# A change to a kernel

A Trainium2 kernel in raw Bass. Each change is traced through the code before it is run; then its result is given, and at the end why.

## The inputs

From the reference program:

~~~python
kernel_name = 'mk_hybrid_d2_jaxref_r8_b9fbe5'
~~~

The reference program's inputs, by name, type and shape:

~~~text
L0_attn_a_x: float32 [16, 256, 128]
L0_attn_a_ln_w: float32 [128]
L0_attn_a_ln_b: float32 [128]
L0_attn_a_w_qkv: float32 [128, 192]
L0_attn_a_w_out: float32 [64, 128]
L0_attn_b_Wg: float32 [128, 128]
L0_attn_b_Wc: float32 [128, 128]
L0_attn_b_w1: float32 [128, 128]
L0_attn_b_w2: float32 [128, 128]
L0_attn_b_w3: float32 [128, 128]
L0_attn_b_ln_w: float32 [128]
L0_attn_b_ffn_w: float32 [128]
L0_ffn_router_w: float32 [160, 128]
L0_ffn_expert_bias: float32 [160]
L0_ffn_w_gate: float32 [160, 64, 128]
L0_ffn_w_down: float32 [160, 128, 64]
L0_ffn_w_gate_shared: float32 [64, 128]
L0_ffn_w_down_shared: float32 [128, 64]
L1_attn_a_W_in: float32 [128, 512]
L1_attn_a_b_in: float32 [512]
L1_attn_a_conv_w: float32 [256, 1, 4]
L1_attn_a_conv_b: float32 [256]
L1_attn_a_A: float32 [256, 16]
L1_attn_a_C: float32 [256, 16]
L1_attn_a_Dp: float32 [256]
L1_attn_a_W_out: float32 [256, 128]
L1_attn_a_b_out: float32 [128]
L1_attn_b_wq: float32 [128, 128]
L1_attn_b_wk: float32 [128, 128]
L1_attn_b_wv: float32 [128, 128]
L1_attn_b_wo: float32 [128, 128]
L1_ffn_W_r: float32 [128, 128]
L1_ffn_W_k: float32 [128, 128]
L1_ffn_W_v: float32 [128, 128]
L1_ffn_mu_r: float32 [128]
L1_ffn_mu_k: float32 [128]
~~~

## The kernel

This version passes the check below. Parts that the changes do not touch are left out, as marked.

~~~python
from contextlib import ExitStack
import concourse.bass as bass
from concourse import mybir
F32 = mybir.dt.float32
BF16 = mybir.dt.bfloat16
I32 = mybir.dt.int32
ACT = mybir.ActivationFunctionType
ALU = mybir.AluOpType
AX = mybir.AxisListType
P = 128
D = 128
SEQ = 256
NSEQ = 16
TOK = NSEQ * SEQ
TILES = TOK // P
# ... lines 16 to 20 left out
DH = 8
SPLIT = 6 * DH
HROWS = 64
NEG = -1.0e30
# ... lines 25 to 27 left out
        self.sem = ctx.enter_context(nc.semaphore(name))
        self.per, self.steps, self.start = per, steps, start
    def at(self, run, i, c=None):
        return i * self.per + (self.start + run * self.steps * self.per + (self.per if c is None else c))
# ... lines 32 to 36 left out
def program(nc, a):
    ctx = ExitStack()
    with ctx:
        def sb(name, shape, dt=F32):
            return ctx.enter_context(nc.sbuf_tensor(name, shape, dt))
        signals = []
        def signal(name, per=1, steps=STEPS, start=START):
            s = Signal(nc, ctx, name, per, steps, start)
            signals.append(s)
            return s
        def semaphore(name):
            return ctx.enter_context(nc.semaphore(name))
        psum = ctx.enter_context(nc.psum_tensor("psum", [P, 8, 512], F32))
        X = sb("X", [P, TILES, D])
        ident = sb("ident", [P, P])
        identb = sb("identb", [P, P], BF16)
        mask_kq = sb("mask_kq", [P, P], BF16)
        mask_qk = sb("mask_qk", [P, P], BF16)
# ... lines 55 to 65 left out
        arena = sb("arena", [P, ARENA])
        used = [0]
        def view(shape, dt=F32, at=None):
            n = 1
            for k in shape[1:]:
                n *= k
            words = n if dt in (F32, I32) else (n + 1) // 2
            o = used[0] if at is None else at
            used[0] = o + words
            assert used[0] <= ARENA, used[0]
            v = arena[0:shape[0], o:o + words]
            if dt != F32:
                v = v.bitcast(dt)
            if len(shape) > 2:
                names = [f"d{k}" for k in range(len(shape) - 1)]
                v = v.rearrange("p (" + " ".join(names) + ") -> p " + " ".join(names),
                                **{m: k for m, k in zip(names[1:], shape[2:])})
            return v
# ... lines 84 to 96 left out
        def weight(name, shape, dt=F32, src=None):
# ... lines 98 to 104 left out
        for t, n in ((ident, "ident"), (identb, "identb"), (mask_kq, "mask_kq"), (mask_qk, "mask_qk")):
# ... lines 106 to 119 left out
        def inverse_deviations(pool, i, r, second=None):
# ... lines 121 to 123 left out
            pool.tensor_scalar(rstd[:], mv[:, :, 1], scale, offset, ALU.mult, ALU.add).then_inc(f_rstd.sem, 1)
# ... lines 125 to 169 left out
        def cos_vector(dve, layer):
# ... lines 171 to 173 left out
            def squares(s):
                dve.wait_ge(a_qkv.sem, a_qkv.at(0, s))
                dve.tensor_tensor(SQ, QKV[:, :, 0:128], QKV[:, :, 0:128], ALU.mult).then_inc(a_sq.sem, 1)
                dve.wait_ge(a_sq.sem, a_sq.at(0, s))
                dve.tensor_reduce(SS, SQ.rearrange("p t (h d) -> p t h d", d=DH), AX.X, ALU.add).then_inc(a_ss.sem, 1)
            def normal(s):
# ... lines 180 to 183 left out
                for k in range(2):
                    dve.tensor_tensor(
                        QN[:, k], QKV[:, :, 64 * k:64 * k + 64].rearrange("p t (h d) -> p t h d", d=DH),
                        RN[:, :, 8 * k:8 * k + 8].unsqueeze(3).broadcast_to([P, TPI, 8, DH]), ALU.mult).then_inc(link.sem, link.one())
# ... lines 188 to 198 left out
            def divide(i):
# ... lines 200 to 203 left out
                dve.tensor_tensor(OT, psum[:, 3, 0:256], REC, ALU.mult).then_inc(a_ot.sem, 1)
            def add(i):
                dve.wait_ge(a_y.sem, a_y.at(0, i))
                xs = X[:, bass.ds(i * TPI, TPI), :].rearrange("p t d -> p (t d)")
                dve.tensor_tensor(xs, psum[:, 0, :], xs, ALU.add).then_inc(a_x.sem, 1)
            def step(i, u, first=False, left=STEPS):
                if left >= 1:
                    normal(i + 1)
                if not first:
                    add(i - 1)
# ... lines 214 to 234 left out
            add(STEPS - 1)
            dve.wait_ge(a_x.sem, a_x.end(0))
        def psum_b16(bank):
            return psum[:, bank, :].bitcast(BF16).rearrange("p (c q) -> p c q", q=SEQ)
        def split3(dve, link, src, rest, parts, done, copied, run, i):
# ... lines 240 to 242 left out
            dve.tensor_tensor(rest, src, parts[:, :, 0, :], ALU.subtract).then_inc(link.sem, link.one())
# ... lines 244 to 246 left out
            dve.tensor_tensor(parts[:, :, 2, :], rest, parts[:, :, 1, :], ALU.subtract).then_inc(done.sem, 1)
# ... lines 248 to 331 left out
        def query_rows(dve, parts, rows, n, done):
            for part, u, k in ((0, 0, 3), (1, 3, 2), (2, 5, 1)):
                dve.tensor_copy(rows_of(rows, u, k), parts[:, :, part, :].unsqueeze(2).broadcast_to([P, n, k, DH])).then_inc(done.sem, 1)
# ... lines 335 to 337 left out
        def head_scores(pe, bank, kt, qt, k):
            pe.matmul(psum[:, bank, 0:256], kt[0:k, 0:128], qt[0:k, :], start=True, stop=False, skip_group_check=True)
            pe.matmul(psum[:, bank, 256:384], kt[0:k, 128:256], qt[0:k, 128:256], start=False, stop=False, skip_group_check=True)
        def diagonal_first(pe, bank, kt, qt, k):
            v = psum[:, bank, 0:384].rearrange("p (b q) -> p b q", q=P)
            pe.matmul(v[:, 0:3:2, :], kt[0:k, 0:128], qt[0:k, :].rearrange("k (b q) -> k b q", q=P), start=True, stop=True, skip_group_check=True)
            return pe.matmul(v[:, 1, :], kt[0:k, 128:256], qt[0:k, 128:256], start=True, stop=True, skip_group_check=True)
        def mask_scores(pe, bank):
            v = psum[:, bank, :].rearrange("p (a q) -> p a q", q=256)[:, :, 0:128]
            return pe.matmul(v, identb[:], mask_kq[:].unsqueeze(1).broadcast_to([P, 2, P]), start=False, stop=True, skip_group_check=True)
        def head_of(n, r):
            return 4 * r + (n + r + 1) % 4
        def weigh_values(pe, n, vp, pr, between=None):
            for half in range(2):
                for kt in range(2):
                    if between is not None and half + kt:
                        between()
                    for r in range(4):
                        lo, hi = (0, 256) if kt == 0 else (128, 256)
                        mm = pe.matmul(psum[32 * r:32 * r + 32, 3, 256 * half + lo:256 * half + hi],
# ... lines 358 to 360 left out
                                       skip_group_check=True, tile_position=(0, 32 * r))
            return mm
        def cos_tensor(pe, layer):
            pe.wait_ge(constants, 17)
            def project(s):
# ... lines 366 to 368 left out
                for j in range(TPI):
                    mm = pe.matmul(psum[:, 1 + j // 2, 192 * (j % 2):192 * (j % 2) + 192], XT[:, P * j:P * j + P],
                                   w_qkv[:], start=True, stop=True, skip_group_check=True)
                mm.then_inc(a_qkv_ps.sem, 1)
            def transposes(s):
                pe.wait_ge(a_qrows.sem, a_qrows.at(0, s))
                pe.wait_ge(a_krows.sem, a_krows.at(0, s))
                for b in range(2):
                    for k, rows in ((0, Qs), (1, Ks)):
# ... lines 378 to 380 left out
                        for c in range(4):
                            for t in range(2):
                                h = (2 * b + t) * 8 + 2 * c
                                mm = pe.transpose(psum_b16(1 + k)[:, c, P * t:P * t + P],
                                                  rows[:, h:h + 2, :].rearrange("p h k -> p (h k)"), identb[:])
                        mm.then_inc(a_tr.sem, 1)
            def scores(i, u, n):
# ... lines 388 to 391 left out
                for r in range(4):
                    b, h = head_of(n, r) // 8, head_of(n, r) % 8
                    c, lo = h // 2, HROWS * (h % 2)
                    head_scores(pe, 4 + r, KT[lo:lo + HROWS, u, b, c], QT[lo:lo + HROWS, u, b, c], SPLIT)
# ... lines 396 to 405 left out
            def output(i):
                pe.wait_ge(a_ot.sem, a_ot.at(0, i))
                for b in range(2):
                    for t in range(2):
                        mm = pe.matmul(psum[:, 0, P * (2 * b + t):P * (2 * b + t) + P], OT[:, P * t:P * t + P],
                                       w_out[:, b, :], start=True, stop=True, skip_group_check=True)
# ... lines 412 to 460 left out
        def front_stats(dve, i, r):
            link = Order(f_link, r, i)
            for j in range(TPI):
                dve.bn_stats(stats[:, j, :], X[:, bass.ds(i * TPI + j, 1), :].rearrange("p a d -> p (a d)")).then_inc(link.sem, link.one())
# ... lines 465 to 472 left out
        def front_scale(dve, i, r, saved=None, saved_run=0):
# ... lines 474 to 477 left out
            for j in range(TPI):
                dve.tensor_scalar(XN[:, j, :], X[:, bass.ds(i * TPI + j, 1), :].rearrange("p a d -> p (a d)"),
                                  mv[:, j, 0:1], rstd[:, j:j + 1], ALU.subtract, ALU.mult).then_inc(f_xn.sem, 1)
# ... lines 481 to 523 left out
        def glru_vector(dve, i, run, ahead, between):
            link = Order(g_link, 0, i)
            dve.wait_ge(g_beta.sem, g_beta.at(0, i))
            dve.tensor_tensor(BETA, psum[:, 2, :], BETA, ALU.mult).then_inc(link.sem, link.one())
# ... lines 528 to 530 left out
            for b in range(2):
                s = slice(SEQ * b, SEQ * b + SEQ)
                dve.tensor_tensor_scan(HX[:, s], KEEP[:, s], BETA[:, s], 0.0, ALU.mult, ALU.add).then_inc(g_hx.sem, 1)
# ... lines 534 to 537 left out
            dve.scalar_tensor_tensor(HN, HX, ffn_w[:, 0:1], RMS, ALU.mult, ALU.mult).then_inc(g_hn.sem, 1)
            between(1)
            dve.wait_ge(g_sig.sem, g_sig.at(0, i))
            dve.tensor_tensor(GATE, psum[:, 4, :], GATE, ALU.mult).then_inc(link.sem, link.one())
            dve.wait_ge(link.sem, link.so_far())
            dve.tensor_tensor(GATE, psum[:, 5, :], GATE, ALU.mult).then_inc(g_gate.sem, 1)
# ... lines 544 to 547 left out
            xs = X[:, TPI * i:TPI * i + TPI, :].rearrange("p t d -> p (t d)")
            dve.tensor_tensor(xs, psum[:, 6, :], xs, ALU.add).then_inc(link.sem, link.one())
# ... lines 550 to 568 left out
        def glru_tensor(pe, i, between):
# ... lines 570 to 584 left out
            for j in range(TPI):
                s = slice(P * j, P * j + P)
                pe.matmul(psum[:, 6, s], HX[:, s], ident[:], start=True, stop=False, skip_group_check=True)
                mm = pe.matmul(psum[:, 6, s], GATE[:, s], w2_t[:], start=False, stop=True, skip_group_check=True)
# ... lines 589 to 607 left out
        def ffn_vector(dve, layer):
            r, run = front_run(layer), earlier(layer)
            dve.memset(XS[:, :, 0:1], 0.0).then_inc(h_zero, 1)
            dve.tensor_scalar(one_minus_mu[:], mu[:], -1.0, 1.0, ALU.mult, ALU.add).then_inc(h_zero, 1)
            def step(i, left=STEPS):
                last = left == 0
                link = Order(h_link, run, i)
                for m in range(2):
                    dve.wait_ge(h_prev.sem, h_prev.at(run, i, m + 1))
                    dve.scalar_tensor_tensor(MIX[:, m], XS[:, :, 1:SEQ + 1], mu[:, m:m + 1], MIX[:, m],
                                             ALU.mult, ALU.add).then_inc(h_mix.sem, 1)
# ... lines 619 to 625 left out
                dve.tensor_tensor(KK, KK, KK, ALU.mult).then_inc(h_k.sem, 1)
                dve.wait_ge(h_v.sem, h_v.at(run, i))
                dve.wait_ge(h_r.sem, h_r.at(run, i))
                dve.tensor_tensor(R_, psum[:, 3, :], R_, ALU.mult).then_inc(h_mul.sem, 1)
                dve.wait_ge(h_mul.sem, h_mul.at(run, i))
                xs = X[:, bass.ds(i * TPI, TPI), :].rearrange("p t d -> p (t d)")
                dve.tensor_tensor(xs, R_, xs, ALU.add).then_inc(link.sem, link.one())
# ... lines 633 to 727 left out
        def mamba_vector(dve, layer):
# ... lines 729 to 746 left out
            def convolve(i):
# ... lines 748 to 750 left out
                for k in range(TAPS):
                    if k:
                        dve.wait_ge(m_conv.sem, m_conv.at(0, i, 2 * k))
                    for e in range(E2):
                        if k == 0:
                            ins = dve.tensor_scalar(XCS[:, e], XP[:, e, :, 0:SEQ], conv_w[:, e, 0:1], conv_b[:, e:e + 1], ALU.mult, ALU.add)
                        else:
                            ins = dve.scalar_tensor_tensor(XCS[:, e], XP[:, e, :, k:k + SEQ], conv_w[:, e, k:k + 1], XCS[:, e], ALU.mult, ALU.add)
# ... lines 759 to 764 left out
            with dve.Fori(0, STEPS) as i:
# ... lines 766 to 768 left out
                for e in range(E2):
                    dve.scalar_tensor_tensor(ym(e), XC[:, e, bass.ds(i * W, W)], m_d[:, e:e + 1], psum[:, 1 + e, :], ALU.mult, ALU.add).then_inc(m_ym.sem, 1)
                for e in range(E2):
                    dve.wait_ge(m_ym.sem, m_ym.at(0, i, e + 1))
                    dve.tensor_tensor(ym(e), ym(e), Z[:, e, bass.ds(i * W, W)], ALU.mult).then_inc(m_ym.sem, 1)
                xt = X[:, bass.ds(i * TPI, TPI), :]
                dve.tensor_tensor(xt, xt, m_bo[:].unsqueeze(1).broadcast_to([P, TPI, D]), ALU.add).then_inc(m_x.sem, 1)
                dve.wait_ge(m_x.sem, m_x.at(0, i, 1))
                dve.wait_ge(m_out.sem, m_out.at(0, i))
                xs = X[:, bass.ds(i * TPI, TPI), :].rearrange("p t d -> p (t d)")
                dve.tensor_tensor(xs, psum[:, 3, :], xs, ALU.add).then_inc(m_x.sem, 1)
# ... lines 780 to 800 left out
                for t in range(first, last):
                    if t == 0:
                        act.wait_ge(m_spread, 16 * HALF * (g + 1))
                        act.activation(H[:, g, 0:1], U[:, g, 0:1], ACT.Tanh).then_inc(m_h[g], 1)
                    else:
                        act.wait_ge(m_h[g], t)
                        act.activation(H[:, g, t:t + 1], U[:, g, t:t + 1], ACT.Tanh, bias=H[:, g, t - 1:t]).then_inc(m_h[g], 1)
            with act.Fori(0, STEPS // 2) as i:
                step(i)
            part = SEQ // (STEPS // 2)
            for k in range(STEPS // 2):
                step(STEPS // 2 + k)
                recur(0, part * k, part * k + part)
            recur(1, 0, SEQ)
        def mamba_sync(sp, layer):
            def spread(g):
                sp.wait_ge(m_u.sem, m_u.at(0, (g + 1) * STEPS // 2 - 1))
                if g:
                    sp.wait_ge(m_spread, 16 * HALF)
                for s in range(HALF):
                    sp.dma_start(U[STATE * s:STATE * s + STATE, g, :], U16[:, HALF * g + s, :]).then_inc(m_spread, 16)
            def collect(g):
                sp.wait_ge(m_h[g], SEQ)
                for s in range(HALF):
                    sp.dma_start(H16[:, HALF * g + s, :], H[STATE * s:STATE * s + STATE, g, :]).then_inc(m_gather, 16)
            spread(0)
            spread(1)
            collect(0)
            sp.wait_ge(m_gather, 16 * HALF)
            collect(1)
        def mamba_tensor(pe, layer):
            r = front_run(layer)
            with pe.Fori(0, STEPS) as i:
                front_tensor(pe, i, r)
                pe.wait_ge(f_xt.sem, f_xt.at(r, i))
                pe.wait_ge(m_xp.sem, m_xp.before(0, i))
                for e in range(2 * E2):
                    mm = pe.matmul(psum[:, 1 + e, :], w_in[:, e, :], XT[:], start=True, stop=True)
                mm.then_inc(m_in.sem, 1)
                pe.wait_ge(m_conv.sem, m_conv.at(0, i))
                pe.wait_ge(m_u.sem, m_u.before(0, i))
                for e in range(E2):
                    mm = pe.matmul(psum[0:STATE, 5, :], m_a[:, e, :], XCS[:, e].rearrange("p b q -> p (b q)"), start=(e == 0), stop=(e == E2 - 1))
                mm.then_inc(m_u_ps.sem, 1)
            def output(i):
                pe.wait_ge(m_ym.sem, m_ym.before(0, i))
                for e in range(E2):
                    mm = pe.matmul(psum[:, 1 + e, :], m_ct[:, e, :], H16[:, bass.ds(i * 2, 2), :].rearrange("p b q -> p (b q)"), start=True, stop=True)
                mm.then_inc(m_y_ps.sem, 1)
                pe.wait_ge(m_ym.sem, m_ym.at(0, i))
                pe.wait_ge(m_x.sem, m_x.before(0, i))
                for j in range(TPI):
                    s = slice(P * j, P * j + P)
                    for e in range(E2):
                        mm = pe.matmul(psum[:, 3, s], YM[:, e, s], m_wo[:, e, :], start=(e == 0), stop=(e == E2 - 1), skip_group_check=True)
                mm.then_inc(m_out.sem, 1)
            for g in range(2):
                pe.wait_ge(m_gather, 16 * HALF * (g + 1))
                with pe.Fori(g * STEPS // 2, (g + 1) * STEPS // 2) as i:
                    output(i)
        used[0] = 0
        NH = 16
        w_qkvt = weight("w_qkvt", [D, 3 * D])
        w_ot = weight("w_ot", [D, D])
        cos = weight("cos", [P, TPI, DH // 2])
        sin = weight("sin", [P, 2, TPI, DH // 2])
        MROW = SPLIT
        SCORE_K = SPLIT + 3
        QKV3 = view([P, 3, TPI, D])
        RT = view([P, 2, TPI, NH, DH])
        RU = view([P, 2, TPI, NH, DH])
        RL = view([P, 2 * TPI * NH, DH])
        RH = view([P, 2 * TPI * NH, 3, DH], BF16)
        QS2 = view([P, TPI * NH, HROWS], BF16)
        KS2 = view([P, TPI * NH, HROWS], BF16)
        QT2 = view([P, 2, 2, NH // 2, SEQ], BF16)
        KT2 = view([P, 2, 2, NH // 2, SEQ], BF16)
        VP2 = view([P, 2, TPI, NH, 32])
        PARTS = 4
        PR2 = view([P, PARTS, 3, 4, P])
# ... lines 881 to 886 stand in the diff
        r_qkv_ps = signal("r_qkv_ps", TPI)
        r_qkv = signal("r_qkv", TPI)
        r_split = signal("r_split")
        r_vp = signal("r_vp", 4)
        r_qrows = signal("r_qrows", 3)
        r_krows = signal("r_krows", 3)
        r_tr = signal("r_tr", 12)
        r_qt = signal("r_qt", 8, start=START + 8)
# ... lines 895 to 900 stand in the diff
        r_sel = signal("r_sel", 8)
        r_av = signal("r_av", 8, start=START + 8)
        r_rec = signal("r_rec", 2)
        r_ot = signal("r_ot", 2)
        r_y = signal("r_y")
        r_x = signal("r_x")
# ... lines 907 to 912 stand in the diff
                link = Order(r_link, 0, s)
                dve.wait_ge(r_qkv.sem, r_qkv.at(0, s))
                for k in range(2):
                    x = QKV3[:, k].rearrange("p t (h d) -> p t h d", d=DH // 2)
                    xh = QKV3[:, k].rearrange("p t (h u d) -> p t h u d", u=2, d=DH // 2)
                    c = cos[:].unsqueeze(2).broadcast_to([P, TPI, 2 * NH, DH // 2])
                    dve.tensor_tensor(RT[:, k].rearrange("p t h (u d) -> p t (h u) d", u=2), x, c, ALU.mult).then_inc(link.sem, link.one())
                    for h in range(2):
                        sn = sin[:, h].unsqueeze(2).broadcast_to([P, TPI, NH, DH // 2])
                        dve.tensor_tensor(RU[:, k, :, :, 4 * h:4 * h + 4], xh[:, :, :, 1 - h, :], sn, ALU.mult).then_inc(link.sem, link.one())
                dve.wait_ge(link.sem, link.so_far())
                dve.tensor_tensor(RT, RT, RU, ALU.add).then_inc(link.sem, link.one())
                dve.wait_ge(link.sem, link.so_far())
                split3(dve, link, RT.rearrange("p s t h d -> p (s t h) d"), RL, RH, r_split, r_krows, 0, s)
                dve.wait_ge(r_split.sem, r_split.at(0, s))
                dve.wait_ge(r_tr.sem, r_tr.before(0, s))
                query_rows(dve, RH[:, 0:TPI * NH], QS2, TPI * NH, r_qrows)
                link.close()
            def largest(s, heads):
# ... lines 932 to 946 stand in the diff
                dve.tensor_tensor(ML, ML, QS2[:, :, MROW + 1], ALU.subtract).then_inc(r_mrows.sem, 1)
                dve.wait_ge(r_mrows.sem, r_mrows.at(0, s, 4))
                dve.tensor_copy(QS2[:, :, MROW + 2], ML).then_inc(r_mrows.sem, 1)
            def divide(i, b):
                dve.wait_ge(r_av.sem, r_av.at(0, i, 4 * b + 4))
                dve.wait_ge(r_ot.sem, r_ot.at(0, i, b))
                dve.reciprocal(REC2, psum[:, 3, 256:512]).then_inc(r_rec.sem, 1)
                dve.wait_ge(r_rec.sem, r_rec.at(0, i, b + 1))
                dve.wait_ge(r_y.sem, r_y.before(0, i))
                dve.tensor_tensor(OT2[:, b], psum[:, 3, 0:256], REC2, ALU.mult).then_inc(r_ot.sem, 1)
            def keys(s, u):
                for k in range(4):
                    dve.wait_ge(r_tr.sem, r_tr.at(0, s, 2 * k + 2))
                    dve.wait_ge(r_sc.sem, r_sc.before(0, s - 1))
                    dve.tensor_copy(KT2[:, u, k // 2, 4 * (k % 2):4 * (k % 2) + 4], psum_b16(TURN_BANKS[2 * k + 1])).then_inc(r_kt.sem, 1)
            def add(i):
                dve.wait_ge(r_y.sem, r_y.at(0, i))
                xs = X[:, bass.ds(i * TPI, TPI), :].rearrange("p t d -> p (t d)")
                dve.tensor_tensor(xs, psum[:, 0, :], xs, ALU.add).then_inc(r_x.sem, 1)
            def step(i, u, first=False, left=STEPS):
                if left >= 1:
                    largest(i + 1, range(0, 8))
                if not first:
                    add(i - 1)
                if left >= 1:
                    largest(i + 1, range(8, 2 * NH))
                divide(i, 0)
                if left >= 1:
                    largest_rows(i + 1)
                if left >= 2:
                    turn(i + 2)
                divide(i, 1)
                if left >= 2:
                    keys(i + 2, u)
                if left >= 3:
                    front(i + 3)
            front(0)
            turn(0)
            front(1)
            keys(0, 0)
            largest(0, range(2 * NH))
            largest_rows(0)
            turn(1)
            front(2)
            keys(1, 1)
            step(0, 0, first=True)
            step(1, 1)
            with dve.Fori(1, STEPS // 2 - 2) as i2:
                for u in range(2):
                    step(i2 * 2 + u, u)
            for i in range(STEPS - 4, STEPS):
                step(i, i % 2, left=STEPS - 1 - i)
            add(STEPS - 1)
            dve.wait_ge(r_x.sem, r_x.end(0))
        def rope_scalar(act, layer):
            r = front_run(layer)
            def tokens(s):
                act.wait_ge(f_xt_ps.sem, f_xt_ps.at(r, s))
                act.wait_ge(r_qkv_ps.sem, r_qkv_ps.before(0, s))
                act.activation(XT[:], psum[:, 0, :], ACT.Copy).then_inc(f_xt.sem, 1)
            def projected(s, j):
                act.wait_ge(r_qkv_ps.sem, r_qkv_ps.at(0, s, j + 1))
                if j == 0:
                    act.wait_ge(r_split.sem, r_split.before(0, s))
                    act.wait_ge(r_vp.sem, r_vp.before(0, s))
                act.activation(QKV3[:, :, j, :], psum[:, max(0, j - 1), 0:384].rearrange("p (s c) -> p s c", s=3), ACT.Copy).then_inc(r_qkv.sem, 1)
            def rows(s):
                act.wait_ge(r_split.sem, r_split.at(0, s))
                act.wait_ge(r_tr.sem, r_tr.before(0, s))
                key_rows(act, RH[:, TPI * NH:], KS2, r_krows)
            def transposed(s, u, k):
                act.wait_ge(r_tr.sem, r_tr.at(0, s, k + 1))
                if k < 8:
                    b, hh = k // 4, k // 2 % 2
                    act.wait_ge(r_sc.sem, r_sc.before(0, s - 1))
                else:
                    b, hh = (k - 8) // 2, k % 2
                    act.wait_ge(r_s1.sem, r_s1.at(0, s))
                act.activation(QT2[:, u, b, 4 * hh:4 * hh + 4], psum_b16(TURN_BANKS[k]), ACT.Copy).then_inc(r_qt.sem, 1)
            def weigh(i, g):
                act.wait_ge(r_sc.sem, r_sc.at(0, i, g + 1))
                act.wait_ge(r_av.sem, r_av.at(0, i, g - PARTS + 1))
                act.activation(PR2[:, g % PARTS].rearrange("p b r q -> p r b q"), psum[:, 4:8, 0:384].rearrange("p r (b q) -> p r b q", q=P), ACT.Exp, scale=DH ** -0.5).then_inc(r_exp.sem, 1)
            def step(i, u, left=STEPS):
                weigh(i, 0)
                weigh(i, 1)
                weigh(i, 2)
                if left >= 2:
                    tokens(i + 2)
                weigh(i, 3)
                if left >= 2:
                    projected(i + 2, 0)
                weigh(i, 4)
                if left >= 2:
                    projected(i + 2, 1)
                weigh(i, 5)
                if left >= 2:
                    projected(i + 2, 2)
                    projected(i + 2, 3)
                weigh(i, 6)
                weigh(i, 7)
                if left >= 1:
                    transposed(i + 1, 1 - u, 8)
                    transposed(i + 1, 1 - u, 9)
                if left >= 1:
                    transposed(i + 1, 1 - u, 10)
                    transposed(i + 1, 1 - u, 11)
                if left >= 2:
                    rows(i + 2)
                    for k in range(0, 8, 2):
                        transposed(i + 2, u, k)
            tokens(0)
            for j in range(TPI):
                projected(0, j)
            rows(0)
            for k in range(0, 8, 2):
                transposed(0, 0, k)
            tokens(1)
            for j in range(TPI):
                projected(1, j)
            for k in range(8, 12):
                transposed(0, 0, k)
            rows(1)
            for k in range(0, 8, 2):
                transposed(1, 1, k)
            with act.Fori(0, STEPS // 2 - 2) as i2:
                for u in range(2):
                    step(i2 * 2 + u, u)
            for i in range(STEPS - 4, STEPS):
                step(i, i % 2, left=STEPS - 1 - i)
        def rope_gpsimd(pool, layer):
            r = front_run(layer)
# ... lines 1079 to 1087 stand in the diff
                pool.wait_ge(r_qkv.sem, r_qkv.at(0, s))
                pool.wait_ge(r_av.sem, r_av.before(0, s - 1))
                stand(pool)
                for n in range(4):
                    pool.tensor_copy(VP2[:, u, :, n:NH:4, DH * n:DH * n + DH],
                                     QKV3[:, 2].rearrange("p t (h d) -> p t h d", d=DH)[:, :, n:NH:4, :]).then_inc(r_vp.sem, 1)
            def causal(i):
                for g in range(8):
                    pool.wait_ge(r_exp.sem, r_exp.at(0, i, g + 1))
                    stand(pool)
                    diagonal = PR2[:, g % PARTS, 0:2].rearrange("p b r q -> p (b r) q")
                    pool.affine_select(diagonal, diagonal, [[0, 8], [1, P]], ALU.is_ge, 0.0, base=0,
                                       channel_multiplier=-1).then_inc(r_sel.sem, 1)
            norm(0)
            values(0, 0)
            norm(1)
            values(1, 1)
            norm(2)
            with pool.Fori(0, STEPS // 2 - 2) as i2:
                for u in range(2):
                    causal(i2 * 2 + u)
                    norm(i2 * 2 + u + 3)
                    values(i2 * 2 + u + 2, u)
            causal(STEPS - 4)
            norm(STEPS - 1)
            values(STEPS - 2, 0)
            causal(STEPS - 3)
            values(STEPS - 1, 1)
            causal(STEPS - 2)
# ... lines 1117 to 1123 stand in the diff
                elif j == 1:
                    pe.wait_ge(r_qkv.sem, r_qkv.at(0, s, 1))
                else:
                    pe.wait_ge(r_max.sem, r_max.before(0, s))
                    pe.wait_ge(r_qt.sem, r_qt.at(0, s - 1, 4))
                    pe.wait_ge(r_kt.sem, r_kt.at(0, s - 1))
                pe.matmul(psum[:, max(0, j - 1), 0:384], XT[:, P * j:P * j + P], w_qkvt[:], start=True, stop=True, skip_group_check=True).then_inc(r_qkv_ps.sem, 1)
            def transposes(s, k):
                if k == 0:
                    pe.wait_ge(r_qrows.sem, r_qrows.at(0, s))
                    pe.wait_ge(r_krows.sem, r_krows.at(0, s))
                if k == 8:
                    pe.wait_ge(r_mrows.sem, r_mrows.at(0, s))
                if k == 2:
                    pe.wait_ge(r_exp.sem, r_exp.before(0, s - 1))
                elif k == 7:
                    pe.wait_ge(r_kt.sem, r_kt.at(0, s, 1))
                elif k in (0, 1) or k > 5:
                    pe.wait_ge(r_qt.sem, r_qt.at(0, s, {0: 0, 1: 0, 6: 1}.get(k, max(4, k - 5))))
                if k == 8:
                    pe.wait_ge(r_kt.sem, r_kt.at(0, s))
                b, hh, rows = (k // 4, k // 2 % 2, (QS2, KS2)[k % 2]) if k < 8 else ((k - 8) // 2, k % 2, QS2)
                for c in range(4):
                    for t in range(2):
                        h = (2 * b + t) * NH + 8 * hh + 2 * c
                        mm = pe.transpose(psum_b16(TURN_BANKS[k])[:, c, P * t:P * t + P],
                                          rows[:, h:h + 2, :].rearrange("p h k -> p (h k)"), identb[:])
                mm.then_inc(r_tr.sem, 1)
            def head(t, u, b, h):
                return t[HROWS * (h % 2):HROWS * (h % 2) + HROWS, u, b, h // 2]
            def largest(s, u, heads):
                for m in heads:
                    b, h, bank = m // NH, m % NH, 1 + m % 2
                    if m == 0:
                        pe.wait_ge(r_qt.sem, r_qt.at(0, s, 4))
# ... lines 1159 to 1168 stand in the diff
                    pe.wait_ge(r_qt.sem, r_qt.at(0, i))
                    pe.wait_ge(r_kt.sem, r_kt.at(0, i))
                pe.wait_ge(r_exp.sem, r_exp.at(0, i, g))
                for rr in range(4):
                    mm = diagonal_first(pe, 4 + rr, head(KT2, u, b, head_of(n, rr)), head(QT2, u, b, head_of(n, rr)), SCORE_K)
                    if rr == 3:
                        mm.then_inc(r_sc.sem, 1)
                    if between is not None:
                        between()
            def values(i, u, g, between=None):
                b, n = g // 4, g % 4
                pe.wait_ge(r_sel.sem, r_sel.at(0, i, g + 1))
                if g == 0:
                    pe.wait_ge(r_vp.sem, r_vp.at(0, i))
                if n == 0:
                    pe.wait_ge(r_ot.sem, r_ot.at(0, i, b))
                weigh_values(pe, n, lambda kt, h: VP2[:, u, 2 * b + kt, h, :],
                             lambda kt, r: PR2[:, g % PARTS, 1, r, :] if kt else PR2[:, g % PARTS, 0:3:2, r, :], between).then_inc(r_av.sem, 1)
            def output(i):
                pe.wait_ge(r_ot.sem, r_ot.at(0, i))
                for j in range(TPI):
                    mm = pe.matmul(psum[:, 0, P * j:P * j + P], OT2[:, j // 2, P * (j % 2):P * (j % 2) + P], w_ot[:],
                                   start=True, stop=True, skip_group_check=True)
                mm.then_inc(r_y.sem, 1)
            def step(i, u, first=False, left=STEPS):
                heads = iter(range(2 * NH))
                def one():
                    largest(i + 1, 1 - u, [next(heads)])
                if left >= 1:
                    pe.wait_ge(r_qt.sem, r_qt.at(0, i + 1, 3))
                    pe.wait_ge(r_kt.sem, r_kt.at(0, i + 1, 3))
                scores(i, u, 0)
                some = one if left >= 1 else None
                scores(i, u, 1, some)
                for g in range(8):
                    between = one if g < 4 and left >= 1 else None
                    if g < 6:
                        scores(i, u, g + 2, some if g < 3 else None)
                    if g == 0 and not first:
                        output(i - 1)
                    if g == 1 and left >= 2:
                        pe.wait_ge(r_x.sem, r_x.before(0, i))
                        pe.wait_ge(r_qkv.sem, r_qkv.before(0, i + 2))
                        front_tensor(pe, i + 2, r)
                    if g in (2, 3) and left >= 2:
                        project(i + 2, g - 2)
                    if g == 4 and left >= 2:
                        project(i + 2, 2)
                        project(i + 2, 3)
                    if g in (6, 7) and left >= 1:
                        for k in range(2):
                            transposes(i + 1, 8 + 2 * (g - 6) + k)
                    if between is not None:
                        one()
                    values(i, u, g, between)
                if left >= 2:
                    for k in range(8):
                        transposes(i + 2, k)
            front_tensor(pe, 0, r)
            for j in range(TPI):
                project(0, j)
            pe.wait_ge(r_qkv.sem, r_qkv.at(0, 0))
            for k in range(8):
                transposes(0, k)
            front_tensor(pe, 1, r)
            project(1, 0)
            project(1, 1)
            largest(0, 0, range(2 * NH))
            project(1, 2)
            project(1, 3)
            pe.wait_ge(r_qkv.sem, r_qkv.at(0, 1))
            for k in range(8, 12):
                transposes(0, k)
            for k in range(8):
                transposes(1, k)
            step(0, 0, first=True)
            step(1, 1)
            with pe.Fori(1, STEPS // 2 - 2) as i2:
                for u in range(2):
                    step(i2 * 2 + u, u)
# ... lines 1249 to 1356 left out
        def route_stats(dve, run, h):
            for t in range(HTILES):
                dve.bn_stats(STATS[:, t, :], X[:, HTILES * h + t, :]).then_inc(e_stat.sem, 1)
# ... lines 1360 to 1369 left out
        def normalise(dve, run, i):
            for j in range(TPI):
# ... lines 1372 to 1375 left out
                dve.tensor_scalar(XNH[:, t], X[:, t, :], MV[:, t % HTILES, 0:1], RSTD[:, t % HTILES:t % HTILES + 1],
                                  ALU.subtract, ALU.mult).then_inc(e_xn.sem, 1)
        def route_vector(dve, run, i, last, between):
            dve.wait_ge(e_lg.sem, e_lg.at(run, i))
            dve.wait_ge(e_w.sem, e_w.before(run, i))
            for k in range(2):
                dve.tensor_tensor(PROB[:, 2 * k:2 * k + 2, :], psum[:, LOGITS[k], 0:2 * NE].rearrange("p (t c) -> p t c", t=2),
                                  e_bias[:].unsqueeze(1).broadcast_to([P, 2, NE]), ALU.add).then_inc(e_logit.sem, 1)
# ... lines 1384 to 1387 left out
            dve.tensor_tensor(HE, psum[:, 1, 0:TPI * INTER], SG, ALU.mult).then_inc(e_he.sem, 1)
# ... lines 1389 to 1395 left out
            dve.tensor_reduce(SUM[:], M8[:], AX.X, ALU.add).then_inc(link.sem, link.one())
# ... lines 1397 to 1399 left out
            dve.tensor_scalar(SUM[:], SUM[:], 1e-9, None, ALU.add).then_inc(link.sem, link.one())
# ... lines 1401 to 1404 left out
            dve.scalar_tensor_tensor(REST, REST, 0.0, PROB, ALU.is_lt, ALU.mult).then_inc(link.sem, link.one())
            dve.wait_ge(link.sem, link.so_far())
            dve.tensor_scalar(SUM[:], SUM[:], ROUTED_SCALE, None, ALU.mult).then_inc(link.sem, link.one())
            dve.wait_ge(link.sem, link.so_far())
            dve.tensor_tensor(REST, REST, SUM[:].unsqueeze(2).broadcast_to([P, TPI, NE]), ALU.mult).then_inc(link.sem, link.one())
            dve.wait_ge(link.sem, link.so_far())
            stand(dve)
            for j in range(TPI):
                dve.tensor_tensor_scan(PROB[:, j], ones_row[:], REST[:, j], 0.0, ALU.mult, ALU.add).then_inc(link.sem, link.one())
            dve.wait_ge(link.sem, link.so_far())
            dve.tensor_tensor(PROB, PROB, MASK[:, TPI * i:TPI * i + TPI, :], ALU.mult).then_inc(link.sem, link.one())
# ... lines 1416 to 1420 left out
            dve.tensor_tensor(WEIGHTS[:, TPI * i:TPI * i + TPI, :], C9[:, :, 0:TOPK], C9[:, :, 1:TOPK + 1], ALU.subtract).then_inc(e_w.sem, 1)
            between()
            dve.wait_ge(e_y.sem, e_y.at(run, i))
            xs = X[:, TPI * i:TPI * i + TPI, :].rearrange("p t d -> p (t d)")
            dve.tensor_tensor(xs, psum[:, 5, :], xs, ALU.add).then_inc(e_x.sem, 1)
# ... lines 1426 to 1431 left out
        def slots(dve, run, h):
# ... lines 1433 to 1436 left out
            dve.tensor_scalar(COUNT, COUNT, P - 1, None, ALU.add).then_inc(link.sem, link.one())
# ... lines 1438 to 1442 left out
            dve.tensor_tensor_scan(INCL, ones_row[:], NTILES, 0.0, ALU.mult, ALU.add).then_inc(link.sem, link.one())
            dve.wait_ge(link.sem, link.so_far())
            dve.tensor_tensor(FIRST, INCL, NTILES, ALU.subtract).then_inc(link.sem, link.one())
            for q in range(GROUP):
                ins = dve.scalar_tensor_tensor(JUNK2[:, q], INCL, slot_tile[:, q:q + 1], ones_row[:], ALU.is_le, ALU.mult, accum_out=EXPERT_COL[:, q:q + 1])
# ... lines 1448 to 1450 left out
            dve.tensor_scalar(FIRST, FIRST, float(P), None, ALU.mult).then_inc(link.sem, link.one())
# ... lines 1452 to 1455 left out
        def place(dve, run, t):
# ... lines 1457 to 1460 left out
            dve.scalar_tensor_tensor(SLOTM[:, j], psum[:, 7, 0:NE], 1.0, MASK[:, t, :], ALU.add, ALU.mult).then_inc(s_slotm.sem, 1)
# ... lines 1462 to 1466 left out
        def rows_of_slots(dve, run, i):
            dve.wait_ge(s_s8.sem, s_s8.at(run, TPI * i + TPI - 1))
            dve.tensor_scalar(SLOT[:], S8[:], -1.0, None, ALU.add).then_inc(s_slot.sem, 1)
# ... lines 1470 to 1484 left out
        def sum_rows(dve, t, run):
# ... lines 1486 to 1488 left out
            for k in range(TOPK):
                if k:
                    dve.wait_ge(g_sum.sem, g_sum.at(run, t, k))
                dve.scalar_tensor_tensor(X[:, t, :], GATHERED[:, j, k], WEIGHTS[:, t, k:k + 1], X[:, t, :], ALU.mult, ALU.add).then_inc(g_sum.sem, 1)
# ... lines 1493 to 1587 left out
        def route_tensor(pe, run, h, between):
# ... lines 1589 to 1595 left out
            for i in range(HSTEPS * h, HSTEPS * h + HSTEPS):
                pe.wait_ge(e_xt.sem, e_xt.at(run, i))
                pe.wait_ge(e_logit.sem, e_logit.before(run, i))
                for j in range(TPI):
                    o = psum[:, LOGITS[j // 2], NE * (j % 2):NE * (j % 2) + NE]
                    mm = pe.matmul(o, EXT[:, P * j:P * j + P], router_t[:], start=True, stop=True, skip_group_check=True)
                mm.then_inc(e_lg.sem, 1)
                pe.wait_ge(e_he.sem, e_he.before(run, i))
                for j in range(TPI):
                    mm = pe.matmul(psum[:, 1, INTER * j:INTER * j + INTER], EXT[:, P * j:P * j + P], sh_gate[:], start=True, stop=True, skip_group_check=True)
# ... lines 1606 to 1617 left out
                for j in range(TPI):
                    mm = pe.matmul(psum[:, 5, P * j:P * j + P], HT[:, P * j:P * j + P], sh_down[:], start=True, stop=True, skip_group_check=True)
                mm.then_inc(e_y.sem, 1)
        def count(pe, run, h):
# ... lines 1622 to 1626 left out
            pe.matmul(psum[:, 7, 0:NE], ident[:], FIRST, start=True, stop=True, skip_group_check=True)
            for q in range(GROUP):
                mm = pe.matmul(psum[0:1, 4, P * q:P * q + P], EXPERT_COL[:, q:q + 1], ident[:], start=True, stop=True, skip_group_check=True)
            mm.then_inc(o_row.sem, 1)
        def rank(pe, run, t):
            if t % HTILES:
                pe.wait_ge(s_slotm.sem, s_slotm.at(run, t - 1))
                pe.matmul(psum[:, 7, 0:NE], other_tokens[:], MASK[:, t - 1, :], start=False, stop=True, skip_group_check=True)
            pe.matmul(psum[:, 7, 0:NE], earlier_tokens[:], MASK[:, t, :], start=False, stop=True, skip_group_check=True).then_inc(s_a.sem, 1)
        def experts_tensor(pe, run, h):
# ... lines 1637 to 1643 left out
            def inner(g, p):
# ... lines 1645 to 1647 left out
                for q in range(GROUP):
                    o, lo = P * (q // 2), INTER * (q % 2)
                    mm = pe.matmul(psum[lo:lo + INTER, 2 + 5 * (p % 2), o:o + P], EWB[:, p, q, 0:INTER], XSBT[:, p, P * q:P * q + P],
                                   start=True, stop=True, skip_group_check=True, tile_position=(0, lo))
                mm.then_inc(c_h.sem, 1)
            def results(g, p):
                pe.wait_ge(c_he.sem, c_he.at(hr, g, p + 1))
                pe.wait_ge(c_ysb.sem, c_ysb.at(hr, g, p - 1))
                for q in range(GROUP):
                    c, lo = P * (q // 2), INTER * (q % 2)
                    mm = pe.matmul(psum[:, 3 + 2 * (p % 2) + q % 2, c:c + P], HEB[lo:lo + INTER, p % 2, c:c + P],
                                   EWB[lo:lo + INTER, p, q, INTER:EW], start=True, stop=True, skip_group_check=True, tile_position=(lo, 0))
# ... lines 1660 to 1799 left out
        def _(sp):
# ... lines 1801 to 1815 left out
            for h in range(2):
                sp.dma_start(slot_rows[h].rearrange("(p r) d -> p (r d)", p=P).rearrange("p (n z) -> p n z", z=512),
                             zeros[:].unsqueeze(1).broadcast_to([P, SLOT_TILES * D // 512, 512])).then_inc(cleared, 16)
# ... lines 1819 to 1824 left out
            sp.dma_start(a["out"].rearrange("(t p) d -> p t d", p=P), X[:]).then_inc(stored, 16)
# ... lines 1826 to 1841 left out
        def _(act):
            act.dma_start(X[:], a["x"].rearrange("(t p) d -> p t d", p=P)).then_inc(loaded, 16)
# ... lines 1844 to 1895 left out
def layout(inputs):
# ... lines 1897 to 1916 left out
    out["e_bias"] = contiguous(np.broadcast_to(w("expert_bias").reshape(1, experts), (P, experts)))
# ... lines 1918 to 1935 left out
    out["m_bo"] = contiguous(np.broadcast_to(w("b_out").reshape(1, D), (P, D)))
# ... lines 1937 to 1951 left out
    out["identb"] = np.eye(P, dtype=mybir.dt.np(BF16))
    later = np.arange(P)[:, None] > np.arange(P)[None, :]
    out["mask_kq"] = np.where(later, NEG, 0.0).astype(mybir.dt.np(BF16))
    out["mask_qk"] = np.where(later.T, NEG, 0.0).astype(mybir.dt.np(BF16))
# ... lines 1956 to 1969 left out
~~~

## The check

Each version is built for the chip and then run in the instruction-level simulator with its race detector on. The run must end, and the outputs must be finite and agree with the reference within bounds. A version can fail by a data race, a semaphore race, a deadlock, NaN or inf, wrong values, a read of memory that it has not written, or a refusal by the build. The simulator fills memory that was never written with NaN and refuses most reads of bytes that still belong to an earlier tile.

## Change 1, to the kernel above

~~~diff
--- before.py
+++ after.py
@@ -881,6 +881,8 @@
         REC2 = view([P, SEQ])
         OT2 = view([P, 2, SEQ])
         MX = view([P, TPI, NH])
+        LATER = view([P, 2 * P], BF16)
+        MASKED = view([P, 2, 3 * P], BF16)
         ML = view([P, TPI * NH])
         r_zero = semaphore("r_zero")
         r_link = signal("r_link", 10)
@@ -895,6 +897,7 @@
         r_kt = signal("r_kt", 4, start=START + 4)
         r_s1 = signal("r_s1", 2 * NH)
         r_max = signal("r_max", 4 * NH)
+        r_minus = signal("r_minus")
         r_mrows = signal("r_mrows", 5)
         r_sc = signal("r_sc", 8, start=START + 8)
         r_exp = signal("r_exp", 8, start=START + 8)
@@ -907,6 +910,7 @@
         TURN_BANKS = (1, 2, 4, 5, 6, 7, 1, 2, 1, 2, 1, 2)
         def rope_vector(dve, layer):
             r = front_run(layer)
+            dve.wait_ge(r_zero, 5)
             def front(s):
                 front_vector(dve, s, r)
             def turn(s):
@@ -932,15 +936,16 @@
                 for m in heads:
                     b, h, bank = m // NH, m % NH, 1 + m % 2
                     dve.wait_ge(r_s1.sem, r_s1.at(0, s, m + 1))
-                    dve.tensor_reduce(MX[:, 2 * b, h:h + 1], psum[:, bank, 0:128], AX.X, ALU.max, negate=True).then_inc(r_max.sem, 1)
-                    dve.tensor_reduce(MX[:, 2 * b + 1, h:h + 1], psum[:, bank, 128:384], AX.X, ALU.max, negate=True).then_inc(r_max.sem, 1)
+                    dve.tensor_tensor_reduce(MASKED[:, m % 2, 0:P], psum[:, bank, 0:128], LATER[:, P:], 1.0, NEG, ALU.add, ALU.max, MX[:, 2 * b, h:h + 1]).then_inc(r_max.sem, 1)
+                    dve.tensor_tensor_reduce(MASKED[:, m % 2, P:], psum[:, bank, 128:384], LATER, 1.0, NEG, ALU.add, ALU.max, MX[:, 2 * b + 1, h:h + 1]).then_inc(r_max.sem, 1)
             def largest_rows(s):
                 dve.wait_ge(r_max.sem, r_max.at(0, s))
-                m = MX.rearrange("p t h -> p (t h)")
                 dve.wait_ge(r_tr.sem, r_tr.at(0, s, 8))
-                dve.tensor_copy(QS2[:, :, MROW], m).then_inc(r_mrows.sem, 1)
+                dve.tensor_scalar(ML, MX.rearrange("p t h -> p (t h)"), -1.0, None, ALU.mult).then_inc(r_minus.sem, 1)
+                dve.wait_ge(r_minus.sem, r_minus.at(0, s))
+                dve.tensor_copy(QS2[:, :, MROW], ML).then_inc(r_mrows.sem, 1)
                 dve.wait_ge(r_mrows.sem, r_mrows.at(0, s, 1))
-                dve.tensor_tensor(ML, m, QS2[:, :, MROW], ALU.subtract).then_inc(r_mrows.sem, 1)
+                dve.tensor_tensor(ML, ML, QS2[:, :, MROW], ALU.subtract).then_inc(r_mrows.sem, 1)
                 dve.wait_ge(r_mrows.sem, r_mrows.at(0, s, 2))
                 dve.tensor_copy(QS2[:, :, MROW + 1], ML).then_inc(r_mrows.sem, 1)
                 dve.wait_ge(r_mrows.sem, r_mrows.at(0, s, 3))
@@ -1079,9 +1084,11 @@
             pool.memset(VP2, 0.0).then_inc(r_zero, 1)
             pool.memset(QS2, 0.0).then_inc(r_zero, 1)
             pool.memset(KS2, 0.0).then_inc(r_zero, 1)
-            pool.wait_ge(r_zero, 3)
+            pool.memset(LATER[:, 0:P], 0.0).then_inc(r_zero, 1)
+            pool.tensor_copy(LATER[:, P:], mask_qk[:]).then_inc(r_zero, 1)
+            pool.wait_ge(r_zero, 5)
             pool.memset(KS2[:, :, MROW:MROW + 3], 1.0).then_inc(r_zero, 1)
-            pool.wait_ge(r_zero, 4)
+            pool.wait_ge(r_zero, 6)
             def norm(s):
                 inverse_deviations(pool, s, r)
             def values(s, u):
@@ -1117,7 +1124,7 @@
             causal(STEPS - 1)
         def rope_tensor(pe, layer):
             r = front_run(layer)
-            pe.wait_ge(r_zero, 4)
+            pe.wait_ge(r_zero, 6)
             def project(s, j):
                 if j == 0:
                     pe.wait_ge(f_xt.sem, f_xt.at(r, s))
@@ -1159,10 +1166,8 @@
                         pe.wait_ge(r_kt.sem, r_kt.at(0, s))
                     pe.wait_ge(r_max.sem, r_max.at(0, s, 2 * (m - 1)))
                     q, kk = head(QT2, u, b, h), head(KT2, u, b, h)
-                    pe.matmul(psum[:, bank, 0:128], q[0:SPLIT, 0:128], kk[0:SPLIT, 0:128], start=True, stop=False, skip_group_check=True)
-                    pe.matmul(psum[:, bank, 128:384], q[0:SPLIT, 128:256], kk[0:SPLIT, :], start=False, stop=False, skip_group_check=True)
-                    v = psum[:, bank, 0:384].rearrange("p (a q) -> p a q", q=P)[:, 0:3:2, :]
-                    pe.matmul(v, identb[:], mask_qk[:].unsqueeze(1).broadcast_to([P, 2, P]), start=False, stop=True, skip_group_check=True).then_inc(r_s1.sem, 1)
+                    pe.matmul(psum[:, bank, 0:128], q[0:SPLIT, 0:128], kk[0:SPLIT, 0:128], start=True, stop=True, skip_group_check=True)
+                    pe.matmul(psum[:, bank, 128:384], q[0:SPLIT, 128:256], kk[0:SPLIT, :], start=True, stop=True, skip_group_check=True).then_inc(r_s1.sem, 1)
             def scores(i, u, g, between=None):
                 b, n = g // 4, g % 4
                 if g == 0:
~~~

### Trace

1. Diff, in order.
   - Arena: LATER [128,256] bf16 and MASKED [128,2,384] bf16 are added between MX and ML.
   - Signal r_minus (per 1) is added.
   - rope_vector gains `dve.wait_ge(r_zero, 5)`.
   - `largest`: two negated `tensor_reduce` become two `tensor_tensor_reduce` over banks 1 and 2, with LATER as second input, MASKED as output and MX as accumulator.
   - `largest_rows`: ML takes -MX first, and the copy and subtraction then use ML.
   - Pool: a LATER memset and a copy of mask_qk; r_zero goes from 3/4 to 5/6.
   - PE start wait goes from 4 to 6.
   - PE `largest`: the mask matmul goes, and both score matmuls are start and stop.

2. Space. LATER takes 256/2 = 128 words and MASKED 768/2 = 384 words, so 512 words or 2 KiB per partition. ARENA is in left-out lines, so the total against its assert cannot be formed; the growth is small. The `view` code bitcasts and splits the shapes correctly. The count of semaphores also grows by one, and its total is not shown.

3. Mask layout. Does the mask still cover the same columns? The removed matmul added mask_qk to columns 0:128 and 256:384 of the bank. Now head m, query tile 0 reads `psum[:, bank, 0:128]` with `LATER[:, P:]`, the copy of mask_qk. Query tile 1 reads 128:384 (256 wide) with all of LATER: zeros over 128:256, mask_qk over 256:384. Widths are 128/128 and 256/256, outputs 0:128 and 128:384 of MASKED. mask_qk is NEG where the key index exceeds the query index, the orientation of a bank with queries on partitions. The columns agree.

4. Operand legality. in0 is PSUM fp32, in1 is SBUF bf16, output and accumulator are SBUF, and all start at partition 0. The Trainium skill's PSUM page allows a VectorE instruction one tensor input from PSUM, and here there is exactly one. The arguments `1.0, NEG, ALU.add, ALU.max, MX[...]` read as scale, starting value, two operations, accumulator; the builder's signature is not printed. The accumulator MX is fp32, while only the throwaway MASKED is bf16. Even a maximum rounded through bf16 would cancel, since the same subtracted value enters numerator and denominator of each query's softmax.

5. Two start=True matmuls in one bank. Does the second spoil columns 0:128? The PSUM page says the first-matmul flag clears bits over the bank, not data. Nothing accumulates there afterwards: both matmuls overwrite disjoint columns, 0:128 and 128:384. All 384 columns read by VectorE are written. r_s1 now rides the second matmul, and matmuls complete in program order by the TensorE page, so it covers both. One increment per head remains, matching `signal("r_s1", 2 * NH)`.

6. Bank reuse. PE at m waits `r_max.at(0, s, 2 * (m - 1))`. At m=2 that is 2 increments: both reductions of head 0, the last user of bank 1. At m=31 it is 60: heads 0 to 29, which include the last user of bank 2. r_max is still incremented twice per head, 64 per step.

7. MASKED reuse: is the write by head m ordered after that of m-2 on the same engine? VectorE waits for r_s1 of m+1 counts, and PE issued head m only after r_max counted m-2's two increments. So the wait carries the older writes. At m=0 of step s the value is 64s-2 past START: head 30 of s-1 is done, and it held slot 0. At m=1 it is 64s: head 31 is done, and it held slot 1. The two writes of one head are disjoint. The slots are ordered at prologue, loop and tail alike, since the counts do not depend on the loop form.

8. MX. largest_rows waits `r_max.at(0, s)`, all 64 accumulators, before the new `tensor_scalar` reads them. The next `largest` overwrites MX: that follows `dve.wait_ge(r_minus.sem, r_minus.at(0, s))` on the same queue, so the read has finished. The older second reader of MX is gone.

9. ML: the new write comes earlier than the old one, ahead of the r_mrows waits. Could it overtake step s-1's last `dve.tensor_copy(QS2[:, :, MROW + 2], ML)`? Nothing in largest_rows waits for that copy directly. It does wait `r_tr.at(0, s, 8)`, 12s+8 past START. PE issues transposes in the order (s-1, 8..11), then (s, 0..7): the prologue has `transposes(0, 8..11)` then `transposes(1, 0..7)`, and step i has (i+1, 8..11) then (i+2, 0..7). Transpose k==8 waits `r_mrows.at(0, s-1)`, all five. So reaching 12s+8 entails the fifth copy of s-1. For s=1 the value 20 follows transposes(0,8), for s=7 the value 92 follows transposes(6,8). The suspicion closes there.

10. ML inside a step: write, wait r_minus, copy to row 48 (r_mrows 1), wait 1, subtract in place (2), wait 2, copy (3), wait 3, subtract (4), wait 4, copy (5). Count 5 matches the signal. Sign: MX is now +max and ML is -max, so the rows still hold -max in three bf16 parts.

11. r_zero. Pool increments: VP2, QS2, KS2, LATER low, LATER high make 5; after its wait for 5 the KS2 ones memset makes 6. VectorE's threshold 5 therefore requires all five, and the sixth cannot stand in for one. PE waits 6. The pool lines need nothing from rope_vector before norm(0), so no cycle arises from VectorE waiting at its start. Both LATER halves are written before the first read at `largest(0, ...)`.

12. mask_qk read from Pool is new. GpSimd copies SBUF to SBUF, which is legal. PE waits `constants` 17 in cos_tensor; Pool's order after that load rests on lines left out. Unseen layer-change lines order Pool's memsets over the reused arena after the previous layer, so an order after PE's earlier work is implied but not printed.

13. Deadlock: PE head m still needs only heads to m-2, and VectorE needs head m. r_minus is raised within the layer and awaited by VectorE alone, with s + 1 increments above START matching `at(0, s)`. It advances.

14. Forecast: no printed line shows a fault. The riskiest access is the early ML write, closed by `r_tr.at(0, s, 8)` through the k==8 wait on r_mrows. Residual doubt lies in the unprinted ARENA size, semaphore total, the reduce builder, and Pool's order on mask_qk. The version is expected to pass.

Verdict before the run: it passes the check (chance of passing: 84 in 100).

### Result

The version passed the check. It also gave the right result on a Trainium2 chip.

## Why change 1 passed

A near version failed with a data race:

~~~text
RaceCondition: Single-core race (core 0)
WRITE(arena) without proper synchronization with prior op WRITE(arena) which is DVE instruction #2543, but this WRITE is only synchronized with DVE instructions through #2542.
Prior Instruction I-6644 : DVE TENSOR_TENSOR_REDUCE_ADD_MAX wait:S[r_s1]>=3 out=[dt.bfloat16@arena_set+59264:[[81408, 128], [1, 128]], dt.float32@arena_set+29440:[[40704, 128], [1, 1]]] in=[dt.float32@psum_set+512:[[4096, 128], [1, 128]], dt.bfloat16@arena_set+59136:[[81408, 128], [1, 128]], -1000000000000000000000000000000, 1] isa_opcode=174 verify=True op_name=TENSOR_TENSOR_REDUCE_ADD_MAX rd1_en=True subdim=0 shape=CustomDveShape.TTSS imm2=0.0 row=1 perf_max=0 stateful=False 
[cut]
~~~

From that version to this one:

~~~diff
--- before.py
+++ after.py
@@ -883,5 +883,5 @@
         MX = view([P, TPI, NH])
         LATER = view([P, 2 * P], BF16)
-        MASKED = view([P, 2 * P], BF16)
+        MASKED = view([P, 2, 3 * P], BF16)
         ML = view([P, TPI * NH])
         r_zero = semaphore("r_zero")
@@ -937,6 +937,6 @@
                     b, h, bank = m // NH, m % NH, 1 + m % 2
                     dve.wait_ge(r_s1.sem, r_s1.at(0, s, m + 1))
-                    dve.tensor_tensor_reduce(MASKED[:, 0:P], psum[:, bank, 0:128], LATER[:, P:], 1.0, NEG, ALU.add, ALU.max, MX[:, 2 * b, h:h + 1]).then_inc(r_max.sem, 1)
-                    dve.tensor_tensor_reduce(MASKED, psum[:, bank, 128:384], LATER, 1.0, NEG, ALU.add, ALU.max, MX[:, 2 * b + 1, h:h + 1]).then_inc(r_max.sem, 1)
+                    dve.tensor_tensor_reduce(MASKED[:, m % 2, 0:P], psum[:, bank, 0:128], LATER[:, P:], 1.0, NEG, ALU.add, ALU.max, MX[:, 2 * b, h:h + 1]).then_inc(r_max.sem, 1)
+                    dve.tensor_tensor_reduce(MASKED[:, m % 2, P:], psum[:, bank, 128:384], LATER, 1.0, NEG, ALU.add, ALU.max, MX[:, 2 * b + 1, h:h + 1]).then_inc(r_max.sem, 1)
             def largest_rows(s):
                 dve.wait_ge(r_max.sem, r_max.at(0, s))
~~~

The easiest place to break is MASKED, a scratch output written twice per head and read by no printed line. Here `MASKED[:, m % 2, 0:P]` and `MASKED[:, m % 2, P:]` are disjoint, so the two reductions of a head need no wait between them. Head m reuses the slot of head m-2. PE's `pe.wait_ge(r_max.sem, r_max.at(0, s, 2 * (m - 1)))` precedes the score matmuls, and VectorE then waits for `r_s1`, so both of head m-2's reductions are counted first. Head m-1 need not be counted yet, and it holds the other slot.

The near version had one [P, 2 * P] MASKED: `MASKED[:, 0:P]`, then all of `MASKED`, with no wait between. The message names the prior write: a 128-wide bf16 output at 59264, directly after the LATER operand at 59136 (59136 + 128 = 59264), reading psum +512, which is bank 1. That is the first reduction of an even head. The later write was ordered only through #2542, not #2543; its text is cut, but in code order the next write that overlaps is the same head's second reduction.

The rule comes from the message: overlapping writes of two VectorE instructions need a wait or an explicit drain between them. The near version's behaviour on a chip is not run.

The trace in hindsight. The forecast was right. Step 7 decided it: it found the two writes of one head disjoint and ordered slot reuse through r_max and r_s1. The final step called the early ML write the riskiest; the near run shows the MASKED slots were where a race was met, and step 7 had closed those.

Step 2 rested on the unseen ARENA, step 4 on the unprinted builder signature, step 12 on left-out ordering. The pass settles that the build accepts the space and the reduce, and that the simulator finds no race on mask_qk. The chip run adds a right result there.

To carry over. When a fused reduction gains a throwaway elementwise output, check that output's writes like any other: two writes of one head with neither a wait nor an explicit drain between them must be disjoint, and a slot's reuse must lie behind a counted wait or an explicit drain.
